# A change to a kernel

A Trainium2 kernel in raw Bass. Each change is traced through the code before it is run; then its result is given, and at the end why.

## The inputs

From the reference program:

~~~python
kernel_name = 'mk_gps_d1_gnn_r8_bf3e38'
~~~

The reference program's inputs, by name, type and shape:

~~~text
x: float32 [1250, 768]
src: int32 [21250]
dst: int32 [21250]
L0_gnn_norm_g: float32 [768]
L0_gnn_norm_b: float32 [768]
L0_gnn_W1: float32 [768, 768]
L0_gnn_a_src1: float32 [4, 192]
L0_gnn_a_dst1: float32 [4, 192]
L0_gnn_b1: float32 [768]
L0_gnn_W2: float32 [768, 192]
L0_gnn_a_src2: float32 [2, 96]
L0_gnn_a_dst2: float32 [2, 96]
L0_gnn_b2: float32 [192]
L0_gnn_Wu: float32 [960, 768]
L0_gnn_bu: float32 [768]
L0_mix_qkv_w: float32 [768, 2304]
L0_mix_qkv_b: float32 [2304]
L0_mix_proj_w: float32 [768, 768]
L0_mix_proj_b: float32 [768]
L0_mix_fc1_w: float32 [768, 3072]
L0_mix_fc1_b: float32 [3072]
L0_mix_fc2_w: float32 [3072, 768]
L0_mix_fc2_b: float32 [768]
L0_mix_ln1_w: float32 [768]
L0_mix_ln1_b: float32 [768]
L0_mix_ln2_w: float32 [768]
L0_mix_ln2_b: float32 [768]
L0_ffn_router_w: float32 [4, 768]
L0_ffn_router_b: float32 [4]
L0_ffn_w1: float32 [4, 768, 1536]
L0_ffn_b1: float32 [4, 1536]
L0_ffn_w2: float32 [4, 1536, 768]
L0_ffn_b2: float32 [4, 768]
L0_ffn_ln_g: float32 [768]
L0_ffn_ln_b: float32 [768]
~~~

## The kernel

This version passes the check below. Parts that the changes do not touch are left out, as marked.

~~~python
from contextlib import ExitStack
import concourse.bass as bass
from concourse import mybir
N = 1250
D = 768
TP = 125
NT = N // TP
CH = 418
NCH = 3
NS = CH * NCH
CHUNKS = ((0, 416), (416, 416), (832, 418))
UP_CHUNKS = ((0, 448), (448, 448), (896, 354))
CP = 448
P = 128
KT = D // P
HD2 = D // 2
# ... lines 17 to 23 left out
H2, C2 = 2, 96
# ... lines 25 to 46 left out
        self.eng, self.sem, self.n = eng, sem, 0
    def link(self, ins):
        ins.then_inc(self.sem, 1)
        self.n = self.n + 1
        self.eng.wait_ge(self.sem, self.n)
# ... lines 52 to 54 left out
VC = {}
_c = 0
for _name, _k in VROWS + VROWS2 + [("gnn_b2", 2), ("eps5", 1), ("eps8", 1), ("big", 1), ("tiny", 1)]:
    VC[_name] = _c
    _c += _k
NV = _c
NV1 = sum(k for _, k in VROWS)
NV2 = sum(k for _, k in VROWS2)
PG_WU, PG_W1, PG_W2, PG_WB, PG_KV, PG_Q, PG_PJ, PG_MLP = 0, 6, 12, 14, 16, 28, 34, 40
NRAW = 3
def kv_page(g, k):
    return PG_KV + KT * g + k
def up_page(group, b):
    return PG_MLP + 2 * BEFORE[group] + b
# ... lines 69 to 75 stand in the diff
SIZES = MLP_SIZES + sum(EXP_SIZES, ())
ALL_GROUPS = len(SIZES)
BEFORE = [sum(SIZES[:g]) for g in range(ALL_GROUPS + 1)]
FIRSTS = (0, MLP_GROUPS)
LASTS = (MLP_GROUPS - 1, ALL_GROUPS - 1)
def expert_group(e, g):
    return MLP_GROUPS + sum(len(s) for s in EXP_SIZES[:e]) + g
def block_of(group, b):
    layer = 0 if group < MLP_GROUPS else MLP_GROUPS if group < expert_group(1, 0) else expert_group(1, 0)
# ... lines 85 to 116 left out
    last = (t + 1) * TP - 1
# ... lines 118 to 132 left out
    last = (t + 1) * TP - 1
# ... lines 134 to 144 left out
def gps_layer(nc, A, out):
    ctx = ExitStack()
    with ctx:
# ... lines 148 to 178 left out
        def sem(name):
            name = kept.get(name, (name, 0))[0]
            if name not in sems:
                sems[name] = ctx.enter_context(nc.semaphore(name))
            return sems[name]
        def at(name, value):
            return sem(name), value + kept.get(name, (name, 0))[1]
        def sb(name, shape, dt, stack=ctx):
            return stack.enter_context(nc.sbuf_tensor(name, shape, dt))
# ... lines 188 to 200 left out
        ident = sb("ident", [P, P], fp32)
# ... lines 202 to 204 left out
        V = sb("V", [P, NV], fp32)
# ... lines 206 to 210 left out
        S = sb("S", [TP, NT, 8], fp32)
# ... lines 212 to 226 left out
        raw = [sb(f"raw{q}", [P, D], fp32) for q in range(NRAW)]
# ... lines 228 to 266 left out
        RM = area([("iota", [TP, NS], fp16), ("identb", [TP, TP], bf16), ("Zs", [TP, 2 * CH + TP], bf16)]
# ... lines 268 to 275 left out
                  + [(f"mds{q}", [TP, N], fp32) for q in range(2)],
# ... lines 277 to 280 left out
                  [(f"h{k}{b}", [P, N], f32r) for b in range(2) for k in ("h", "l")] + [("tr0", [P, CP], fp32)]
                  + [(f"T_{k}", [P, HW, CP], f32r) for k in ("hi1", "lo1", "hi2")],
                  [(f"h{k}{b}_", [P, N], f32r) for b in range(2) for k in ("h", "l")] + [("tr0_", [P, CP], fp32)]
                  + [(f"h{k}", [P, N], f32r) for k in ("h2", "l2", "h3")])
# ... lines 285 to 292 stand in the diff
                  + [(f"T_{k}", [P, HW, CP], f32r) for k in ("lo2", "hi3", "lo3")] + [("cp0", [P, CP], fp32)],
                  pages("dw_", range(2)) + [("b2r_", [TP, D], fp32), ("tr1_", [P, CP], fp32), ("tr2_", [P, CP], fp32)]
                  + pages("dw", range(2, 4)) + [("hl3", [P, N], f32r)],
                  pages("dw__", range(2)) + [("b2r__", [TP, D], fp32), ("tr1__", [P, CP], fp32), ("tr2__", [P, CP], fp32)]
                  + [("T_lo2_", [P, HW, CP], f32r), ("qs0", [P, HW, CP], fp32), ("qs1", [P, HW, CP], fp32)],
                  pages("dw___", range(2)) + [("b2r___", [TP, D], fp32), ("tr1___", [P, CP], fp32), ("tr2___", [P, CP], fp32)]
                  + [("xq0", [P, HW, CP], fp32), ("xq1", [P, HW, CP], fp32)])
        RE = area([("c0w", [P, D], fp32), ("c0", [TP, D], fp32), ("a1", [TP, 2, D], fp32), ("bu", [TP, D], fp32),
                   ("xu0", [TP, D], fp32), ("xu1", [TP, D], fp32), ("fx", [P, KT, TP], fp32), ("xu2", [TP, D], fp32)],
# ... lines 302 to 308 stand in the diff
                     ("n_hi", [P, KT, P], f32r), ("n_lo", [P, KT, P], f32r)],
                  [(f"uw_{k}{u}", [P, KT, P], f32r) for u in range(4) for k in ("hi", "lo")]
                  + [("m_e", [P, CP], fp32), ("m_n", [P, CP], fp32)],
                  [(f"x2s{q}", [TP, D], fp32) for q in range(3)] + [(f"ftx{q}", [P, KT, TP], fp32) for q in range(2)]
# ... lines 313 to 317 left out
        wu, w1, wq, wp, dw = (page_list(*a) for a in ((RW, "wu"), (RM, "w1"), (RM, "wq"), (RW, "wp"), (RW, "dw", 4)))
        kvw = [page_list(RM, "kv0"), page_list(RW, "kv1")]
        wbp, uw = page_list(RE, "wb", H2), page_list(RE, "uw", 4)
        hb_hi = [RM[f"hh{b}"] for b in range(4)]
        hb_lo = [RM["hl0"], RM["hl1"], RM["hl2"], RW["hl3"]]
        tr = [RM["tr0"], RW["tr1"], RW["tr2"]]
        T_hi, T_lo = [RM["T_hi1"], RM["T_hi2"], RW["T_hi3"]], [RM["T_lo1"], RW["T_lo2"], RW["T_lo3"]]
        qs = [RW["qs0"][:], RW["qs1"][:]]
# ... lines 326 to 333 left out
        pa = ctx.enter_context(nc.psum_tensor("pa", [P, 4, 512], fp32))
        pb = ctx.enter_context(nc.psum_tensor("pb", [P, 4, 512], fp32))
# ... lines 336 to 339 left out
        def vcol(name, k, parts=P):
            if isinstance(k, int):
                return V[0:parts, VC[name] + k:VC[name] + k + 1]
            return V[0:parts, ds(k + VC[name], 1)]
# ... lines 344 to 361 left out
        def apply_banks(r):
            return ((pb[:, 2, :], pb[:, 3, :]), (pa[:, 0, :], pa[:, 3, :]))[r % 2]
        def project_slot(t):
            return (pb[0:TP, 0:2, 0:HD2], pa[0:TP, 1:3, 0:HD2])[t % 2]
        def q_slot(r):
            return (r - QLAST + 2) % QRING
        def down_slot(group, t):
            if group == LASTS[0]:
                return wide(pa, t % 2)
            return wide((pa, pa, pb, pb)[t % 4], t % 2)
        def down_before(group, t):
            if group == LASTS[0]:
                return NT * group + t - 2
            return NT * group + t - 4 if t >= 4 else NT * (group - 1) + (8, 9, 6, 7)[t]
        def edge_sums(t):
            return pb if t == 1 else pa
# ... lines 378 to 384 stand in the diff
            return (range(4), range(4, KT))[part]
        def columns(t):
            return slice(t * TP, (t + 1) * TP)
        def six(bank4, bank2, m, parts=P, n=TP):
# ... lines 389 to 391 left out
        def _(sp):
            vst = RM["t0_0"]
            for v, name, signal in ((1, "dst", "e_in"), (0, "src", "s_in")):
                sp.dma_start(RM["ei"][:, v, :], A[name].rearrange("(r e) -> r e", e=EPAIR)).then_inc(sem(signal), 16)
            r = 0
            for name, k in VROWS:
                sp.dma_start(vst[r:r + k, 0:P], A[name][0:k * P].rearrange("(r p) -> r p", p=P)).then_inc(sem("v_in"), 16)
                r += k
            r = 0
# ... lines 401 to 407 stand in the diff
                if i >= NRAW:
                    sp.wait_ge(*at("bw_split", i - NRAW + 1))
                for dst, src in srcs:
                    sp.dma_start(dst, src).then_inc(sem(f"bw_in{i % NRAW}"), 16)
            for n in range(3):
                for t in X_LOADS[n]:
                    tile_dma(sp, TOK[:, t, :], x_t[t], f"x_in{n}")
                if n == 1:
                    for k in range(3, KT):
                        rows_page(PG_WU + k, A["gnn_Wu"][0:D, :], k)
            sp.dma_start(rb[:], A["ffn_router_b"].rearrange("(a n) -> a n", a=1)).then_inc(sem("rb_in"), 16)
            tile_dma(sp, RE["a1"][:, 0, :], A["gnn_a_src1"].rearrange("h c -> (h c)").partition_broadcast(TP), "a1_in")
            tile_dma(sp, RE["a1"][:, 1, :], A["gnn_a_dst1"].rearrange("h c -> (h c)").partition_broadcast(TP), "a1_in")
# ... lines 421 to 426 left out
            for t in range(NT):
# ... lines 428 to 437 left out
                if t == XFIRST + 1:
                    for k in range(3):
                        rows_page(PG_W1 + k, A["gnn_W1"], k)
# ... lines 441 to 445 left out
            tile_dma(sp, edge_rows(0)[:], md_d[0], "md_in0")
            w2s = A["gnn_W2"].rearrange("(k p) n -> p k n", p=P)
            for k in range(2):
                i, n = PG_W2 + k, (4, 2)[k]
# ... lines 450 to 456 stand in the diff
                if L >= 2:
                    l2, p = divmod(L - 2, NT)
                    sp.wait_ge(*at("at_mn", (STEPS1 + H2 * (p + 1)) if l2 else H1 * (p + 1)))
                tile_dma(sp, edge_rows(L)[:], md_d[t], f"md_in{s}")
            def kv_load(g, k):
                i = kv_page(g, k)
                rows = A["mix_qkv_w"].rearrange("(k p) n -> k p n", p=P)[k]
                page_load(i, (raw[i % NRAW][:, 0:HD2], rows[:, D + g * HD2:D + (g + 1) * HD2]),
                          (raw[i % NRAW][:, HD2:D], rows[:, 2 * D + g * HD2:2 * D + (g + 1) * HD2]))
# ... lines 466 to 470 left out
            for v, name in enumerate(("gnn_a_src2", "gnn_a_dst2")):
                tile_dma(sp, RE["a2"][:, 2 * v:2 * v + 2, :].rearrange("p h c -> p (h c)"), A[name].rearrange("h c -> (h c)").partition_broadcast(TP), "a2_in")
# ... lines 473 to 539 left out
            def quarter_in(s):
                sp.wait_ge(*at("up_mm", PROD0[LAST_PAIR[s]] + 7))
                for h in range(2):
                    sp.dma_start(RW[f"xq{h}"][:], xq_d[h]).then_inc(sem("xq_in"), 16)
# ... lines 544 to 557 left out
            sp.wait_ge(*at("up_mm", PROD0[MLP_GROUPS]))
            sp.wait_ge(*at("h_lo", JOB0[MLP_GROUPS]))
            for e in range(EXP):
                sp.dma_start(RE["pre"][:, e, :].rearrange("p (k n) -> p k n", k=KT), w1e[:, e, :, 0:P]).then_inc(sem("pre_in"), 16)
            for t in range(NT):
                sp.wait_ge(*at("dn_acc", NT * (MLP_GROUPS - 1) + t + 1))
# ... lines 564 to 566 left out
            for e in range(TOPK):
                ei_ = eis[e]
                for g in range(len(EXP_SIZES[e])):
# ... lines 570 to 574 left out
                    if e + g == 0:
                        sp.wait_ge(*at("c_sum", 3 * PAIRS[MLP_GROUPS]))
# ... lines 577 to 604 left out
        def _(pe):
            def token_tile(slot, t, blocks, weights, pages_=None, between=lambda k: None):
                cols = columns(t)
                for k, ((xh_, xl_), (wh_, wl_)) in enumerate(zip(blocks, weights)):
                    if pages_ is not None and t == 0:
                        pe.wait_ge(*at("bw_split", pages_[k] + 1))
# ... lines 611 to 616 left out
            def six_transposes(bank4, bank2, src):
                for m in range(KT):
                    last = nc.tensor.transpose(six(bank4, bank2, m), src[:, m * P:(m + 1) * P], ident[0:TP, 0:TP])
# ... lines 620 to 624 left out
            for k in range(2):
                last = nc.tensor.matmul(pb[0:NT, 2, k * P:k * P + NEP], RM["cmm"][:, k, :], ident[0:NEP, 0:NEP], start=True, stop=True)
            last.then_inc(sem("e_bb"), 1)
            pe.wait_ge(*at("s_f", 1))
            for v in range(2):
                for half in range(2):
                    last = nc.tensor.transpose(pb[0:TP, 1, (2 * v + half) * EW:(2 * v + half) * EW + NEP],
                                               RM["ef"][:, v, half * TP:(half + 1) * TP], ident[0:NEP, 0:NEP])
            last.then_inc(sem("e_tr"), 1)
            pe.wait_ge(*at("v_in", 16 * (len(VROWS) + len(VROWS2) + 1)))
# ... lines 635 to 641 stand in the diff
            nc.tensor.matmul(pb[0:1, 3, 32:32 + NT], RM["bc"][:, 2:3], tri[:], start=True, stop=True).then_inc(sem("e_row"), 1)
            turns = {}
            def turns_of(t):
                if t < NT:
# ... lines 646 to 649 left out
            def edge_counts(t):
                acc = edge_sums(t)
                if t == 1:
                    pe.wait_ge(*at("v_cp", 1))
# ... lines 654 to 716 left out
            def half_tile(n, used=0):
                c, t = unit(n)
                cols, bank = columns(t), pb[0:TP, 2 + n % 2, 0:HD2]
                for k, ((xh_, xl_), (wh_, wl_)) in enumerate(zip(X, w1)):
                    if n == 0:
                        pe.wait_ge(*at("bw_split", PG_W1 + k + 1))
# ... lines 723 to 756 left out
            def weights_back_part(s, part):
                i = STEPS1 + s
                if part:
                    pe.wait_ge(*at("at_ex", i + 1))
                    nc.tensor.transpose(pb[0:TP, 2 + s, 0:TP], sm[i % 3][:, columns(NT - 1)], ident[0:TP, 0:TP]).then_inc(sem(f"tb{s}"), 1)
# ... lines 762 to 813 left out
            def second_layer(t):
                pe.wait_ge(*at("o1_lo", t + 1))
                pe.wait_ge(*at("bw_split", PG_W2 + 2))
# ... lines 817 to 819 left out
            def layer_products(t, blocks):
                for m in blocks:
                    for x_, n in ((RX["o1h"], 2 * C1), (RX["o1l"], C1)):
                        last = nc.tensor.matmul(layer_bank(t)[:, 0:n], x_[:, m, 0:TP], RE[f"w2c{m // 4}"][:, m % 4, 0:n],
                                                start=(m == 0 and n == 2 * C1), stop=(m == KT - 1), skip_group_check=True)
                return last
            def spread2(t):
                pe.wait_ge(*at("g2_s", t + 1))
                pe.wait_ge(*at("h2_ev", t + 1))
                spread_columns(layer_bank(t), S2[:, t, :], H2).then_inc(sem("ssb2_mm"), 1)
            def out2_back(t):
                pe.wait_ge(*at("at_n", STEPS1 + H2 * (t + 1)))
# ... lines 832 to 850 stand in the diff
            spread(2 * NT - 1)
            weights_back(1)
            gather(0)
            pe.wait_ge(*at("ssb_ev", 2 * NT))
# ... lines 855 to 892 left out
            def mix_back(t):
# ... lines 894 to 896 left out
                six_transposes(pa[:, 1, :], pa[:, 2, :], normed(t)[:]).then_inc(sem("xm_tr"), 1)
# ... lines 898 to 926 left out
            def q_job(r):
# ... lines 928 to 931 left out
                for kk in range(KT):
                    if r == 0:
                        pe.wait_ge(*at("bw_split", PG_Q + kk + 1))
# ... lines 935 to 1008 left out
            def up_job(group, b, c, j):
                o, n = UP_CHUNKS[c]
                wh_, wl_ = uw[slot_of(group, b)]
                pe.wait_ge(*at("bw_split", up_page(group, b) + 1))
# ... lines 1013 to 1029 left out
            def half_product(bank, slot, half, right, fresh):
                wh_, wl_ = uw[slot]
                xh_, xl_ = right
# ... lines 1033 to 1045 left out
            def seven_products(group):
# ... lines 1047 to 1052 left out
                pe.wait_ge(*at("bw_split", up_page(group, 1) + 1))
# ... lines 1054 to 1096 left out
            def norm_transposes(t):
                if t == NT - 1:
                    pe.wait_ge(*at("dn_acc", NT * MLP_GROUPS - 1))
# ... lines 1100 to 1102 left out
                    scaled_sums(pa[:, 0, :], t).then_inc(sem("y_sum"), 1)
# ... lines 1104 to 1128 left out
            pe.wait_ge(*at("up_act", JOB0[MLP_GROUPS]))
# ... lines 1130 to 1153 left out
        def _(pool):
            ch = Chain(pool, sem("pool_chain"))
# ... lines 1156 to 1196 left out
            def split(i, hi, lo, src):
                pool.wait_ge(*at(f"bw_in{i % NRAW}", page_landed(i)))
                ch.link(g_.tensor_copy(hi, src))
                g_.tensor_tensor(lo, src, hi.bitcast(fp32), ALU.subtract).then_inc(sem("bw_split"), 1)
            def split_page(i, pair):
                split(i, pair[0][:], pair[1][:], raw[i % NRAW][:])
# ... lines 1203 to 1206 left out
            g_.memset(RX["G2"][:, :, :, C2:C2 + 1], 1.0).then_inc(sem("g2_one"), 1)
            pool.wait_ge(*at("sn", 2))
            pool.wait_ge(*at("ssb_mm", 2 * NT))
            for k in range(2):
                pool.wait_ge(*at("at_st", 3 + 2 * k))
                i, n = PG_W2 + k, (4, 2)[k]
                w = RE[f"w2c{k}"]
                split(i, w[:, :, 0:C1], w[:, :, C1:2 * C1], raw[i % NRAW][:, 0:n * C1].rearrange("p (k n) -> p k n", n=C1))
# ... lines 1215 to 1221 stand in the diff
            for q in range(2):
                last = g_.memset(RT[f"vt{q}"][:, :, P:P + 2], 1.0)
            last.then_inc(sem("vt_one"), 1)
# ... lines 1225 to 1235 left out
            for k in range(KT):
                split_page(PG_Q + k, wq[k])
# ... lines 1238 to 1248 left out
            g_.tensor_tensor(RE["n_lo"][:], KVf[:, :, 0:P], RE["n_hi"][:].bitcast(fp32), ALU.subtract).then_inc(sem("mats"), 1)
# ... lines 1250 to 1261 left out
            def pair_split(group):
                n = 2 * PAIRS[group]
                r1, r2 = [raw[up_page(group, b) % NRAW] for b in range(2)]
                for s, r in enumerate((r1, r2)):
                    i = up_page(group, s)
                    pool.wait_ge(*at("up_mm", slot_before(group, s)))
                    pool.wait_ge(*at(f"bw_in{i % NRAW}", page_landed(i)))
                    ch.link(g_.tensor_copy(uw[s][0][:], blocks_view(r[:])))
                    g_.tensor_tensor(uw[s][1][:], blocks_view(r[:]), uw[s][0][:].bitcast(fp32), ALU.subtract).then_inc(sem("s_split"), 1)
# ... lines 1271 to 1276 left out
                for s, r in ((2, r1), (3, r2)):
                    pool.wait_ge(*at("up_mm", slot_before(group, s)))
                    ch.link(g_.tensor_copy(uw[s][0][:], blocks_view(r[:])))
                    g_.tensor_tensor(uw[s][1][:], blocks_view(r[:]), uw[s][0][:].bitcast(fp32), ALU.subtract).then_inc(sem("bw_split"), 1)
# ... lines 1281 to 1300 left out
            for g in range(1, ALL_GROUPS):
                if g == MLP_GROUPS:
# ... lines 1303 to 1305 left out
                    pool.wait_ge(*at("bw_split", up_page(g, 0) + 1))
# ... lines 1307 to 1316 left out
        def _(act):
            A_ = nc.scalar.activation
            ch = Chain(act, sem("act_chain"))
            for k in range(3):
                i = PG_WU + k
                act.dma_start(raw[i % NRAW][:], A["gnn_Wu"][k * P:(k + 1) * P, :]).then_inc(sem(f"bw_in{i % NRAW}"), 16)
            act.wait_ge(*at("s_in", 16))
            A_(RM["ef"][:, 0, :], RM["ei"][:, 0, :], ACT.Copy).then_inc(sem("s_f"), 1)
            act.wait_ge(*at("e_tr", 1))
            A_(RM["ec"][:, 0:4 * EW].rearrange("p (v n) -> p v n", v=4)[:, :, 0:NEP],
               pb[0:TP, 1, 0:4 * EW].rearrange("p (v n) -> p v n", v=4)[:, :, 0:NEP], ACT.Copy).then_inc(sem("e_ec"), 1)
            def page_high(i, hi, **kw):
                act.wait_ge(*at(f"bw_in{i % NRAW}", page_landed(i)))
                A_(hi[:], raw[i % NRAW][:], **kw).then_inc(sem("bw_hi"), 1)
            for k in range(3):
                page_high(PG_WU + k, wu[k][0], func=ACT.Copy)
# ... lines 1333 to 1339 stand in the diff
                for n, dst in enumerate((X_hi[:, :, columns(u)], RE["fx"][:])):
                    if n and u:
                        act.wait_ge(*at("x_lo", u))
                    A_(dst[:, 0:4, :], pb[:, 3, 0:4 * TP].rearrange("p (m n) -> p m n", m=4), ACT.Copy)
                    last = A_(dst[:, 4:6, :], pb[:, 2, 0:2 * TP].rearrange("p (m n) -> p m n", m=2), ACT.Copy)
                last.then_inc(sem("x_ev"), 1)
            act.wait_ge(*at("v_cp", 1))
            def moments_of(u):
                junk = RE["c0"][:]
                act.wait_ge(*at(*x_landed(u)))
                ch.link(A_(junk, TOK[:, u, :], ACT.Copy, accum_out=st[:, u, 0, 0:1]))
                ch.link(A_(mv[:, u, 0:1], st[:, u, 0, 0:1], ACT.Copy, scale=-1.0 / D))
                ch.link(A_(junk, TOK[:, u, :], ACT.Square, bias=mv[:, u, 0:1], accum_out=st[:, u, 0, 1:2]))
                A_(mv[:, u, 1:2], st[:, u, 0, 1:2], ACT.Copy, scale=1.0 / D).then_inc(sem("ln_mv"), 1)
            for u in range(2):
                moments_of(u)
            for t in range(NT):
                tiles = ln_tiles(t)
                if tiles:
                    a, b = tiles[0], tiles[-1] + 1
                    act.wait_ge(*(at("ln_mv", b) if b <= ACT_MOMENTS else at("ln_ag", b - ACT_MOMENTS)))
                    A_(ve[:, 0, a:b], mv[:, a:b, 1], ACT.Sqrt, bias=eps["eps5"]).then_inc(sem("ln_sd"), 1)
                if t == 8:
                    act.wait_ge(*at("ln_v", 1))
                    A_(ve[:, 2, :], ve[:, 1, :], ACT.Sqrt, bias=eps["eps5"])
                    A_(ve[:, 3, :], ve[:, 1, :], ACT.Sqrt, bias=eps["eps8"]).then_inc(sem("ln_sd"), 1)
# ... lines 1366 to 1372 left out
                A_(t0[:].rearrange("p (c n) -> p c n", c=NCH), edge_sums(t)[0:TP, 0:NCH, 0:CH], ACT.Copy).then_inc(sem("e_sb"), 1)
# ... lines 1374 to 1379 left out
                A_(t0[:, 0:N], t0[:, 0:N], ACT.Ln, bias=V[0:TP, VC["tiny"]:VC["tiny"] + 1]).then_inc(sem("e_ln"), 1)
                if tiles:
                    act.wait_ge(*at("ln_rs", ln_group(t)))
                    for u in tiles:
                        A_(TOK[:, u, :], TOK[:, u, :], ACT.Identity, scale=rs[:, 0, u:u + 1], bias=nm[:, u:u + 1]).then_inc(sem("ln_xn"), 1)
# ... lines 1385 to 1387 left out
            for k in range(KT):
                if k == 3:
                    x_out(NT - 1)
                    for m in range(3, KT):
                        i = PG_W1 + m
                        act.wait_ge(*at("bw_split", i - NRAW + 1))
                        act.dma_start(raw[i % NRAW][:], A["gnn_W1"][m * P:(m + 1) * P, :]).then_inc(sem(f"bw_in{i % NRAW}"), 16)
# ... lines 1395 to 1400 left out
            A_(w2(RE["c0"][:]), pa[0:TP, 2:4, 0:HD2], ACT.Copy).then_inc(sem("c0_ev"), 1)
# ... lines 1402 to 1409 left out
            def above(i):
# ... lines 1411 to 1414 left out
                A_(rr(i)[:], src, ACT.Relu, scale=-(1 - NEG) / NEG, bias=s_dst(i)).then_inc(sem("at_r"), 1)
            def above_part(s, part):
                i, cols = STEPS1 + s, part_of(part)
# ... lines 1418 to 1421 left out
            def weights_part(s, part):
                i, cols = STEPS1 + s, part_of(part)
                new, old, ratio = nb[:, i % 4:i % 4 + 1], rden[:, 4 + s:5 + s], rden[:, 6 + s:7 + s]
                if part:
# ... lines 1426 to 1428 left out
                    A_(sm[i % 3][:, cols], sm[i % 3][:, cols], ACT.Exp, bias=new).then_inc(sem("at_ex"), 1)
# ... lines 1430 to 1432 left out
                A_(sm[i % 3][:, cols], sm[i % 3][:, cols], ACT.Exp, bias=old).then_inc(sem(f"xa{s}"), 1)
# ... lines 1434 to 1437 left out
            def least_above(i):
                j = i % 4
                act.wait_ge(*at("at_mn", i + 1))
                A_(nb[:, 4 + j:5 + j], mx[:, j:j + 1], ACT.Relu, scale=-(1 - NEG) / NEG, bias=s_dst(i)).then_inc(sem("at_r1"), 1)
            def minus_max(i):
                j = i % 4
                act.wait_ge(*at("at_r1", i + 1 if i < STEPS1 else i - 1))
                A_(nb[:, j:j + 1], nb[:, 4 + j:5 + j], ACT.Identity, scale=-1.0, bias=mx[:, j:j + 1]).then_inc(sem("at_nb"), 1)
            def weights(i):
# ... lines 1447 to 1449 left out
                A_(sm[i % 3][:], sm[i % 3][:], ACT.Exp, bias=nb[:, j:j + 1]).then_inc(sem("at_ex"), 1)
            def back_out(i):
# ... lines 1452 to 1454 left out
                A_(RX[f"PT{i % 2}"][:, 0:4 * TP], pa[0:TP, 0, 0:4 * TP], ACT.Copy).then_inc(sem("at_e0"), 1)
            def divided(i):
# ... lines 1457 to 1464 left out
                A_(dst, src, ACT.Identity, scale=rden[:, j:j + 1]).then_inc(sem("at_n"), 1)
# ... lines 1466 to 1472 left out
            def last_high(part):
# ... lines 1474 to 1476 left out
                for m in blocks_of(part):
                    last = A_(RX["o1h"][:, m, 0:TP], six(pb[:, 2, :], pb[:, 3, :], m), ACT.Identity, bias=vcol("gnn_b1", m))
                last.then_inc(sem("o1_hi"), 1)
            def h2_out(t):
                act.wait_ge(*at("h2_mm", t + 1))
                A_(RX["G2"][:, t, :, 0:C2], layer_bank(t)[:, C1:2 * C1].rearrange("p (g n) -> p g n", g=H2), ACT.Copy).then_inc(sem("h2_lo"), 1)
            def scores2_out(t):
                act.wait_ge(*at("ssb2_mm", t + 1))
                A_(RX["ssb2"][:, :, columns(t)], layer_bank(t)[:, 0:H2 * TP].rearrange("p (h n) -> p h n", h=H2), ACT.Copy,
                   scale=-NEG).then_inc(sem("ssb2_ev"), 1)
            def out2_high(t):
                act.wait_ge(*at("o2_tr", t + 1))
# ... lines 1489 to 1495 stand in the diff
                scores_out(n)
                if n == NT - 1:
                    act.wait_ge(*at("ssb_ev", NT))
# ... lines 1499 to 1560 left out
            def norm_scale(t):
                act.wait_ge(*at(*normed_in(t)))
                A_(normed(t)[:], normed(t)[:], ACT.Copy, scale=rs[:, 2, t:t + 1]).then_inc(sem("xs_a"), 1)
# ... lines 1564 to 1608 left out
            def q_parts(r):
# ... lines 1610 to 1614 left out
                A_(RE[f"qr{r % 2}"][:, 0:w], pb[:, r % 2, 0:w], ACT.Relu, bias=vcol("mix_qkv_b", m)).then_inc(sem("q_e"), 1)
            def z_out(r):
# ... lines 1617 to 1620 left out
                A_(RE[f"zb{r % 2}"][:, 0:w], apply_banks(r)[1][:, 0:w], ACT.Copy).then_inc(sem("z_cp"), 1)
# ... lines 1622 to 1627 left out
            def root(tag, t, name, first=0):
                act.wait_ge(*at(f"{tag}_ag", t + 1 - first))
                A_(ve[:, 3, t:t + 1], mv[:, t, 1:2], ACT.Sqrt, bias=eps[name]).then_inc(sem(f"{tag}_sd"), 1)
            def normal(tag, t, out_, in_):
                act.wait_ge(*at(f"{tag}_rs", t + 1))
                A_(out_, in_, ACT.Identity, scale=rs[:, 0, t:t + 1], bias=nm[:, t:t + 1]).then_inc(sem(f"{tag}_xh"), 1)
# ... lines 1634 to 1671 left out
            def job_out(group, n, func, bias, src):
# ... lines 1673 to 1681 left out
                A_(z, z if src is None else src, ACT.Identity if func == "mish" else func, bias=bias(b)).then_inc(sem("up_act"), 1)
            def high_part(s, out_, in_, ready):
                act.wait_ge(*at("t_st", T_STEPS * s + ready))
                A_(out_, in_, ACT.Copy).then_inc(sem("t_hi"), 1)
            def up(group, func, bias):
# ... lines 1687 to 1693 left out
                for s, last in enumerate(LASTS):
                    if group == last:
                        act.wait_ge(*at("xq_in", 32 * s + 32))
                        for h in range(2):
                            A_(quarter(0, 1)[h], RW[f"xq{h}"][:], ACT.Copy).then_inc(sem("t_hi"), 1)
# ... lines 1699 to 1706 left out
            def pair_out(group, func, bias):
                i, p = PAIRS[group], PROD0[group]
                def keep(q, n):
                    A_(cp[q], pb[:, 0, 0:CP], ACT.Copy).then_inc(sem("u_cp"), 1)
# ... lines 1711 to 1745 left out
            A_(uw[0][0][:], RE["pre"][:, ds(first, 1), :].rearrange("p e (k n) -> p (e k) n", k=KT), ACT.Copy).then_inc(sem("pre_hi"), 1)
# ... lines 1747 to 1766 left out
            def spread_of(t):
                act.wait_ge(*at("f_mean", t + 1))
                A_(RE["sq"][:], TK[:, t, :], ACT.Square, bias=mv[:, t, 0:1], accum_out=st[:, t, 0, 1:2]).then_inc(sem("f_sq"), 1)
                act.wait_ge(*at("f_sq", t + 1))
                A_(ve[:, 3, t:t + 1], st[:, t, 0, 1:2], ACT.Sqrt, scale=1.0 / D, bias=eps["eps5"]).then_inc(sem("f_sd"), 1)
# ... lines 1772 to 1776 left out
        def _(dve):
# ... lines 1778 to 1846 left out
            def edge_table(t):
                mds = RM[f"mds{t % 2}"]
                dve.wait_ge(*at("e_ln", t + 1))
                v.tensor_tensor(mds[:], mds[:], RM[f"t0_{t % 2}"][:, 0:N], ALU.subtract).then_inc(sem("e_md"), 1)
# ... lines 1851 to 1854 left out
            def page_low(i, pair, gain=1.0):
                dve.wait_ge(*at("bw_hi", i + 1))
                v.scalar_tensor_tensor(out=pair[1][:], in0=raw[i % NRAW][:], scalar=gain, in1=pair[0][:].bitcast(fp32),
                                       op0=ALU.mult, op1=ALU.subtract).then_inc(sem("bw_split"), 1)
# ... lines 1859 to 1891 left out
            def gained_page(k):
                i = PG_W1 + k
                dve.wait_ge(*at("bw_hi", i + 1))
                if k == 0:
                    dve.wait_ge(*at("zsel_ok", 1))
                    v.tensor_scalar(RE["c0w"][:], raw[i % NRAW][:], vcol("gnn_norm_b", k), None, ALU.mult).then_inc(sem("c0_w"), 1)
# ... lines 1898 to 1952 left out
            def masked_part(s, part):
                i, cols = STEPS1 + s, part_of(part)
# ... lines 1955 to 1963 left out
            def minus_max(s, part):
                i = STEPS1 + s
                low = mx[:, i % 4:i % 4 + 1] if part else mx[:, 4 + s:5 + s]
# ... lines 1967 to 1970 left out
            def slopes_part(s, part):
                i, cols = STEPS1 + s, part_of(part)
# ... lines 1973 to 1975 left out
                                       op0=ALU.mult, op1=ALU.add).then_inc(sem("at_st" if part else f"sa{s}"), 1)
            def back_out_part(s, part):
# ... lines 1978 to 1985 left out
                v.tensor_copy(dst[:, 4 * TP:8 * TP], pa[0:TP, 1, 0:4 * TP]).then_inc(sem("at_ev"), 1)
                dve.wait_ge(*at("at_tr", 3 * i + 3))
                v.tensor_copy(dst[:, columns(NT - 2)], pa[0:TP, 2, 0:TP]).then_inc(sem("at_ev"), 1)
            def denominator_of_both(s):
# ... lines 1990 to 1994 left out
                v.reciprocal(rden[:, i % 4:i % 4 + 1], both_parts(s)[:, C2:C2 + 1]).then_inc(sem("at_rd"), 1)
# ... lines 1996 to 1999 left out
                                       ).then_inc(sem("at_st"), 1)
            def back_out(i):
                if i >= 2:
                    dve.wait_ge(*at("at_o", i - 1))
                for q, (a, b) in enumerate(GROUPS):
                    if q:
                        dve.wait_ge(*at("at_tr", 3 * i + q + 1))
                        v.tensor_copy(RX[f"PT{i % 2}"][:, a * TP:b * TP], pa[0:TP, q, 0:(b - a) * TP]).then_inc(sem("at_ev"), 1)
# ... lines 2008 to 2025 left out
            def scores2(t):
                rows = RX["G2"][:, t, :, 0:C2]
                dve.wait_ge(*at("h2_lo", t + 1))
                v.tensor_tensor(rows, layer_bank(t)[:, 0:C1].rearrange("p (g n) -> p g n", g=H2), rows, ALU.add).then_inc(sem("h2_ev"), 1)
# ... lines 2030 to 2032 left out
                for k in range(2):
                    for h in range(H2):
                        last = v.scalar_tensor_tensor(out=RX["pr2"][:, 2 * k + h, :], in0=RX["G2"][:, t, h, 0:C2], scalar=1.0,
# ... lines 2036 to 2038 left out
                        last.then_inc(sem("g2_s"), 1)
                if t >= NT - 2:
                    last.then_inc(sem("g2_d"), 1)
# ... lines 2042 to 2049 stand in the diff
                dve.wait_ge(*at("wb_mm", t + 1))
                dve.wait_ge(*at(f"xw_in{t % 3}", 32 * (t // 3 + 1)))
                v.tensor_tensor(w2(xw[:]), pb[0:TP, 0:2, 0:HD2], w2(xw[:]), ALU.add).then_inc(sem("xg_ev"), 1)
            for n in range(2 * NT):
# ... lines 2054 to 2117 left out
            def split_tile(t, ft, ready, done):
                cols = columns(t)
                dve.wait_ge(*at(ready, t + 1))
                ch.link(v.tensor_copy(X_hi[:, :, cols], ft))
                v.tensor_tensor(X_lo[:, :, cols], ft, X_hi[:, :, cols].bitcast(fp32), ALU.subtract).then_inc(sem(done), 1)
# ... lines 2123 to 2133 left out
            for n in range(2 * NT):
# ... lines 2135 to 2147 left out
                if n == NT:
                    dve.wait_ge(*at("kvp", NT))
                    v.tensor_copy(RT["KVf"][:, 0:3, :], pa[:, 3, 0:3 * (P + 2)].rearrange("p (m n) -> p m n", m=3)).then_inc(sem("kvf"), 1)
            dve.wait_ge(*at("kvp", 2 * NT))
            v.tensor_copy(RT["KVf"][:, 3:6, :], pa[:, 0, 0:3 * (P + 2)].rearrange("p (m n) -> p m n", m=3)).then_inc(sem("kvf"), 1)
            def queries(r):
# ... lines 2154 to 2161 left out
                v.tensor_tensor(ql, qe, qh.bitcast(fp32), ALU.subtract).then_inc(sem("q_lo"), 1)
            def denominators(c):
# ... lines 2164 to 2171 left out
                v.tensor_tensor(zl, zr, zh.bitcast(fp32), ALU.subtract).then_inc(sem("z_ok"), 1)
            def attended(r):
# ... lines 2174 to 2179 left out
                v.tensor_tensor(X_lo[:, m, o:o + w], at_, X_hi[:, m, o:o + w].bitcast(fp32), ALU.subtract).then_inc(sem("att"), 1)
# ... lines 2181 to 2223 left out
            def hidden(group, mish=None, hook=lambda n: None):
                i = PAIRS[group]
                for n, (b, c) in enumerate(up_order(group)):
# ... lines 2227 to 2229 left out
                    if seven(group) and n == 0:
# ... lines 2231 to 2233 left out
                        if group == FIRSTS[0] + PLAIN:
                            dve.wait_ge(*at("bu_in", 64))
                            v.tensor_tensor(RW["b2r"][:], RW["b2r"][:], RZ["spare"][0:TP, :], ALU.add).then_inc(sem("mb_add"), 1)
# ... lines 2237 to 2261 left out
                    v.tensor_tensor(hb_lo[b][:, o:o + w], z, hb_hi[b][:, o:o + w].bitcast(fp32), ALU.subtract).then_inc(sem("h_lo"), 1)
# ... lines 2263 to 2282 left out
            def graph_bias(group):
                for t in range(3 * PAIRS[group], min(3 * PAIRS[group] + 3, NT)):
                    dve.wait_ge(*at("mb_add", 1))
                    dve.wait_ge(*at("dn_acc", NT * (group - 1) + t + 1))
                    v.tensor_tensor(TK[:, t, :], TK[:, t, :], RW["b2r"][:], ALU.add).then_inc(sem("mb_add"), 1)
            def out_bias(group):
                first = 3 * (PAIRS[group] - PAIRS[MLP_GROUPS])
                for t in range(first, min(first + 3, NT)):
                    dve.wait_ge(*at("b2_add", 2))
                    dve.wait_ge(*at("dn_acc", NT * (group - 1) + t + 1))
                    v.tensor_tensor(TK[:, t, :], TK[:, t, :], RW["b2r"][:], ALU.add).then_inc(sem("b2_add"), 1)
            def quarter_sums(s, n):
# ... lines 2295 to 2298 left out
                def made(out_, x_, y_, op=ALU.subtract):
                    v.tensor_tensor(out_, x_, y_, op).then_inc(sem("t_st"), 1)
# ... lines 2301 to 2359 left out
            for t in range(NT):
                dve.wait_ge(*at("dn_acc", NT * (MLP_GROUPS - 2) + t + 1))
# ... lines 2362 to 2364 left out
                dve.wait_ge(*at("dn_acc", NT * (MLP_GROUPS - 1) + t + 1))
# ... lines 2366 to 2383 left out
            v.tensor_tensor(rt[0:1, 16:17], rt[0:1, 9:10], rt[0:1, 8:9], ALU.subtract).then_inc(sem("r_d"), 1)
# ... lines 2385 to 2387 left out
            v.scalar_tensor_tensor(out=uw[0][1][:], in0=RE["pre"][:, ds(first, 1), :].rearrange("p e (k n) -> p (e k) n", k=KT), scalar=1.0,
                                   in1=uw[0][0][:].bitcast(fp32), op0=ALU.mult, op1=ALU.subtract).then_inc(sem("bw_split"), 1)
# ... lines 2390 to 2407 left out
            def expert(e, mish):
                for g in range(len(EXP_SIZES[e])):
                    grp = expert_group(e, g)
                    hidden(grp, mish, bias_row if e + g == 0 else early_offsets if grp == ALL_GROUPS - 1 else sums_in_jobs(grp))
                    if grp < ALL_GROUPS - 1:
                        for t in range(NT):
                            if e + g:
                                dve.wait_ge(*at("dn_acc", NT * (grp - 1) + t + 1))
                            if seven(grp) and t == 0:
                                dve.wait_ge(*at("b2_add", 2 + min(3 * (PAIRS[grp + 1] - PAIRS[MLP_GROUPS]), NT)))
# ... lines 2418 to 2465 left out
~~~

## The check

Each version is built for the chip and then run in the instruction-level simulator with its race detector on. The run must end, and the outputs must be finite and agree with the reference within bounds. A version can fail by a data race, a semaphore race, a deadlock, NaN or inf, wrong values, a read of memory that it has not written, or a refusal by the build. The simulator fills memory that was never written with NaN and refuses most reads of bytes that still belong to an earlier tile. The race detector takes semaphore waits and drains, with what follows from them, as order. Queue order serves between TensorE's matmuls and transposes, except in the row-tile case below; on another engine it does not order a compute instruction's write after an earlier compute instruction's read, whatever the distance. It also counts as data races, when nothing orders them, two engines on one PSUM bank and 32-partition quadrant, reads included; two matmuls from different row tiles of one tiling mode into one bank and quadrant; and two Pool instructions in which different Q7 cores both read or both write the same 16 partitions, the cores being counted from each operand's start partition. A wait on an engine's compute instruction covers its earlier compute instructions. Most reads of SBUF or PSUM bytes last written under another tensor's name are refused, padding included.

## Change 1, to the kernel above

~~~diff
--- before.py
+++ after.py
@@ -69,7 +69,7 @@
 def down_page(group, k):
     return PG_MLP + 2 * BEFORE[group] + SIZES[group] + k
 def page_loads(i):
-    return 2 if PG_KV <= i < PG_Q else 0 if i == up_page(MLP_GROUPS, 0) else 1
+    return 2 if PG_KV <= i < PG_Q or i == PG_WB + 1 else 0 if i == up_page(MLP_GROUPS, 0) else 1
 def page_landed(i):
     return 16 * sum(page_loads(p) for p in range(i % NRAW, i + 1, NRAW))
 MLP_GROUPS = len(MLP_SIZES)
@@ -285,8 +285,8 @@
         RW = area(pages("wu", range(KT)),
                   [(f"sm{q}", [TP, N], fp32) for q in range(3)] + [("ssb", [TP, H1, N], fp32)],
                   [(f"sm{q}_", [TP, N], fp32) for q in range(3)] + [("out2_0", [TP, H2 * C2], fp32), ("out2_1", [TP, H2 * C2], fp32),
-                   ("o2h0", [C2, H2, TP + 1], f32r), ("o2l0", [C2, H2, TP + 1], f32r), ("o2h1", [C2, H2, TP + 1], f32r),
-                   ("o2l1", [C2, H2, TP + 1], f32r), ("xw0", [TP, D], fp32), ("xw1", [TP, D], fp32), ("xw2", [TP, D], fp32),
+                   ("o2h0", [P, TP + 1], f32r), ("o2l0", [P, TP + 1], f32r), ("o2h1", [P, TP + 1], f32r),
+                   ("o2l1", [P, TP + 1], f32r), ("o2b0", [P, TP + 1], f32r), ("o2b1", [P, TP + 1], f32r), ("xw0", [TP, D], fp32), ("xw1", [TP, D], fp32), ("xw2", [TP, D], fp32),
                    ("gap", [TP, 200], fp32), ("xs2", [TP, D], fp32), ("xs3", [TP, D], fp32)],
                   pages("kv1", range(KT)), pages("wp", range(KT)),
                   pages("dw", range(2)) + [("b2r", [TP, D], fp32), ("tr1", [P, CP], fp32), ("tr2", [P, CP], fp32)]
@@ -302,7 +302,7 @@
                   [("c0w_", [P, D], fp32), ("c0_", [TP, D], fp32), ("a1_", [TP, 2, D], fp32), ("pr", [TP, 4, C1], fp32),
                    ("mdE", [TP, N], fp32)],
                   [("a2", [TP, 4, C2], fp32), ("w2c0", [P, 4, 2 * C1], f32r), ("w2c1", [P, 2, 2 * C1], f32r)]
-                  + [(f"wb_{h}{k}", [C2, D], f32r) for k in range(H2) for h in ("hi", "lo")] + [("rr1", [TP, N], fp32)],
+                  + [(f"wb_{h}{k}", [P, D], f32r) for k in range(H2) for h in ("hi", "lo")] + [("rr1", [TP, N], fp32)],
                   [(f"{k}{q}", [P, CH], fp32) for k in ("qe", "qr", "zb", "at") for q in range(2)]
                   + [("zr", [NHEAD, CH], fp32)] + [(f"z{q}", [P, CH], f32r) for q in range(2)]
                   + [ ("kd", [P, KT, NHEAD], fp32), ("kd_hi", [P, KT, NHEAD], f32r), ("kd_lo", [P, KT, NHEAD], f32r),
@@ -378,7 +378,9 @@
         def graph_slot(u):
             return wide(pa if u >= NT - XFIRST - 1 and (u - NT + XFIRST) % 2 else pb, 0)
         def out2_bank(t):
-            return (pb[0:C2, 2, :], pa[0:C2, 0, :])[t == NT - 1]
+            return (pb[:, 2, :], pa[:, 0, :])[t == NT - 1]
+        def out2_columns(g):
+            return (P, H2 * C2 - P)[g], slice(g * P, (P, H2 * C2)[g])
         def layer_bank(t):
             return (pb[0:TP, 1, :], pa[0:TP, 3, :])[t == NT - 1]
         def blocks_of(part):
@@ -401,7 +403,7 @@
             for name, k in VROWS2:
                 sp.dma_start(vst[r:r + k, P:2 * P], A[name].rearrange("e (r p) -> (e r) p", p=P)).then_inc(sem("v_in"), 16)
                 r += k
-            sp.dma_start(vst[0:2, 2 * P:2 * P + C2], A["gnn_b2"].rearrange("(r p) -> r p", p=C2)).then_inc(sem("v_in"), 16)
+            sp.dma_start(vst[0:1, 2 * P:2 * P + H2 * C2], A["gnn_b2"].rearrange("(a n) -> a n", a=1)).then_inc(sem("v_in"), 16)
             def rows_page(i, W, k, c=0):
                 page_load(i, (raw[i % NRAW][:], W.rearrange("(k p) n -> k p n", p=P)[k, :, c:c + D]))
             def page_load(i, *srcs):
@@ -450,7 +452,8 @@
                 page_load(i, (raw[i % NRAW][:, 0:n * C1].rearrange("p (k n) -> p k n", n=C1), w2s[:, 4 * k:4 * k + n, :]))
             def wb_load(k):
                 i = PG_WB + k
-                page_load(i, (raw[i % NRAW][0:C2, :], A["gnn_Wu"][D + k * C2:D + (k + 1) * C2, :]))
+                n, cols = out2_columns(k)
+                page_load(i, *[(raw[i % NRAW][r:r + n, :], A["gnn_Wu"][D + cols.start:D + cols.stop, :]) for r in range(0, P, n)])
             wb_load(0)
             def count_loads(L):
                 t, s = L % NT, L % 2
@@ -635,7 +638,10 @@
             vst = RM["t0_0"]
             nc.tensor.transpose(pb[:, 0, 0:NV1], vst[0:NV1, 0:P], ident[0:NV1, 0:NV1])
             nc.tensor.transpose(pb[:, 0, P:P + NV2], vst[0:NV2, P:2 * P], ident[0:NV2, 0:NV2])
-            nc.tensor.transpose(pb[0:C2, 0, 2 * P:2 * P + 2], vst[0:2, 2 * P:2 * P + C2], ident[0:2, 0:2]).then_inc(sem("v_tr"), 1)
+            for g in range(H2):
+                n, cols = out2_columns(g)
+                last = nc.tensor.transpose(pb[0:n, 0, 2 * P + g:2 * P + g + 1], vst[0:1, 2 * P + cols.start:2 * P + cols.stop], ident[0:1, 0:1])
+            last.then_inc(sem("v_tr"), 1)
             pe.wait_ge(*at("e_bc", 1))
             nc.tensor.matmul(pb[0:1, 3, 0:NT], RM["bc"][:, 0:1], ident[0:NT, 0:NT], start=True, stop=True)
             nc.tensor.matmul(pb[0:1, 3, 16:16 + NT], RM["bc"][:, 2:3], ident[0:NT, 0:NT], start=True, stop=True)
@@ -832,19 +838,19 @@
                 if 0 < t < NT - 1:
                     pe.wait_ge(*at("o2_lo", t))
                 for g in range(H2):
-                    last = nc.tensor.transpose(out2_bank(t)[:, g * P:g * P + TP], RW[f"out2_{t % 2}"][:, g * C2:(g + 1) * C2], ident[0:TP, 0:TP])
+                    n, cols = out2_columns(g)
+                    last = nc.tensor.transpose(out2_bank(t)[0:n, g * P:g * P + TP], RW[f"out2_{t % 2}"][:, cols], ident[0:TP, 0:TP])
                 last.then_inc(sem("o2_tr"), 1)
             def out2_wu(t):
                 pe.wait_ge(*at("o2_lo", t + 1))
                 pe.wait_ge(*at("bw_split", PG_WB + H2))
                 if t:
                     pe.wait_ge(*at("xg_ev", t))
-                for g in range(H2):
-                    xh_, xl_ = RW[f"o2h{t % 2}"], RW[f"o2l{t % 2}"]
-                    for n, (x_, w_) in enumerate(((xh_, wbp[g][0]), (xh_, wbp[g][1]), (xl_, wbp[g][0]))):
-                        for c in range(2):
-                            last = nc.tensor.matmul(pb[0:TP, c, 0:HD2], x_[:, g, 0:TP], w_[:, c * HD2:(c + 1) * HD2],
-                                                    start=(g == 0 and n == 0), stop=(g == H2 - 1 and n == 2))
+                xh_, xl_, both = (RW[f"o2{k}{t % 2}"] for k in ("h", "l", "b"))
+                (ah_, al_), (bh_, bl_) = wbp
+                for n, (x_, w_) in enumerate(((xh_, ah_), (xh_, al_), (xl_, ah_), (both, bh_), (both, bl_))):
+                    for c in range(2):
+                        last = nc.tensor.matmul(pb[0:TP, c, 0:HD2], x_[:, 0:TP], w_[:, c * HD2:(c + 1) * HD2], start=(n == 0), stop=(n == 4))
                 last.then_inc(sem("wb_mm"), 1)
             pe.wait_ge(*at("g_one", 1))
             weights_back(0)
@@ -1215,7 +1221,13 @@
             for k in range(H2):
                 pool.wait_ge(*at("at_st", 10 + 3 * k))
                 i = PG_WB + k
-                split(i, wbp[k][0][:], wbp[k][1][:], raw[i % NRAW][0:C2, :])
+                n = out2_columns(k)[0]
+                if n < P:
+                    pool.wait_ge(*at("bw_split", PG_WB + k))
+                    ch.link(g_.memset(wbp[k][1][n:P, :].bitcast(fp32), 0.0))
+                pool.wait_ge(*at(f"bw_in{i % NRAW}", page_landed(i)))
+                ch.link(g_.tensor_copy(wbp[k][0][:], raw[i % NRAW][:]))
+                g_.tensor_tensor(wbp[k][1][0:n, :], raw[i % NRAW][0:n, :], wbp[k][0][0:n, :].bitcast(fp32), ALU.subtract).then_inc(sem("bw_split"), 1)
             for k in range(KT):
                 split_page(kv_page(0, k), kvw[0][k])
             pool.wait_ge(*at("at_o", STEPS1))
@@ -1333,7 +1345,10 @@
             act.wait_ge(*at("v_tr", 1))
             A_(V[:, 0:NV1], pb[:, 0, 0:NV1], ACT.Copy)
             A_(V[:, NV1:NV1 + NV2], pb[:, 0, P:P + NV2], ACT.Copy)
-            A_(V[0:C2, VC["gnn_b2"]:VC["gnn_b2"] + 2], pb[0:C2, 0, 2 * P:2 * P + 2], ACT.Copy).then_inc(sem("v_cp"), 1)
+            for g in range(H2):
+                n = out2_columns(g)[0]
+                last = A_(V[0:n, VC["gnn_b2"] + g:VC["gnn_b2"] + g + 1], pb[0:n, 0, 2 * P + g:2 * P + g + 1], ACT.Copy)
+            last.then_inc(sem("v_cp"), 1)
             eps = {name: V[0:TP, VC[name]:VC[name] + 1] for name in ("eps5", "eps8")}
             def x_out(u):
                 act.wait_ge(*at("x_tr", u + 1))
@@ -1489,7 +1504,8 @@
                 if t >= 2:
                     act.wait_ge(*at("wb_mm", t - 1))
                 for g in range(H2):
-                    last = A_(RW[f"o2h{t % 2}"][:, g, 0:TP], out2_bank(t)[:, g * P:g * P + TP], ACT.Identity, bias=vcol("gnn_b2", g, C2))
+                    n = out2_columns(g)[0]
+                    last = A_(RW[f"o2{'hb'[g]}{t % 2}"][0:n, 0:TP], out2_bank(t)[0:n, g * P:g * P + TP], ACT.Identity, bias=vcol("gnn_b2", g, n))
                 last.then_inc(sem("o2_hi"), 1)
             A_(gate[:, 3:4], V[:, VC["eps5"]:VC["eps5"] + 1], ACT.Exp)
             for n in range(2 * NT - 1):
@@ -2042,8 +2058,10 @@
             def out2_low(t):
                 dve.wait_ge(*at("o2_hi", t + 1))
                 for g in range(H2):
-                    last = v.scalar_tensor_tensor(out=RW[f"o2l{t % 2}"][:, g, 0:TP], in0=out2_bank(t)[:, g * P:g * P + TP], scalar=vcol("gnn_b2", g, C2),
-                                                  in1=RW[f"o2h{t % 2}"][:, g, 0:TP].bitcast(fp32), op0=ALU.add, op1=ALU.subtract)
+                    n = out2_columns(g)[0]
+                    low = RW[f"o2b{t % 2}"][n:2 * n, 0:TP] if g else RW[f"o2l{t % 2}"][:, 0:TP]
+                    last = v.scalar_tensor_tensor(out=low, in0=out2_bank(t)[0:n, g * P:g * P + TP], scalar=vcol("gnn_b2", g, n),
+                                                  in1=RW[f"o2{'hb'[g]}{t % 2}"][0:n, 0:TP].bitcast(fp32), op0=ALU.add, op1=ALU.subtract)
                 last.then_inc(sem("o2_lo"), 1)
             def graph_out(t):
                 xw = RW[f"xw{t % 3}"]
~~~

### Trace

1. Hunks in order.
 - `page_loads`: page `PG_WB + 1` = 15 counts two loads (`bw_in0`).
 - `RW` area: `o2h/o2l` go from four [96, 2, 126] tiles to six [128, 126] tiles, with new `o2b0/o2b1`; the `xw` and `xs` tiles move.
 - `RE` area: the `wb_` tiles go from 96 to 128 partitions.
 - `out2_bank` covers all partitions; new `out2_columns`.
 - SP: `gnn_b2` DMA into one row; `wb_load` with one or two sources.
 - PE: bias transposes, out2 transposes, `out2_wu` with five products.
 - Pool: the WB split, with a memset and an extra wait.
 - ACT: copies to `V`, then `out2_high`. DVE: `out2_low`.

2. Column map. H2*C2 = 192. `out2_columns(0)` = (128, 0:128) and `out2_columns(1)` = (64, 128:192). Together they cover the 192 columns once each.

3. Bias. The DMA writes `vst[0:1, 256:448]` and raises `v_in` once, as before, so the PE wait `len(VROWS) + len(VROWS2) + 1` still matches. The row fits `t0_0`, which holds at least N = 1250 columns. The transposes turn [1,128] into `pb[0:128,0,256]` and [1,64] into `pb[0:64,0,257]`. Both start at row 0, so they use no second row tile. ACT copies exactly those partitions to `V`. Column 1 of `gnn_b2` is unwritten from partition 64 up; is it read? The readers are `vcol("gnn_b2", g, n)` with n = 64 for g = 1, so it is not. `v_tr` and `v_cp` sit on the last instruction, which covers the earlier ones.

4. DMA pages. For k = 0, `range(0, 128, 128)` gives one load of Wu rows D..D+127. For k = 1, `range(0, 128, 64)` gives two loads, both of rows D+128..D+191, at partitions 0 and 64. Each source increments `bw_in0` by 16, and `page_loads(15)` = 2. The conditional parses as `2 if (KV range or i == 15) else ...`. Page 18 is next in slot 0, and `page_landed(18)` includes page 15's 32, so later targets follow. The wait needs the full total, as the Trainium skill's DMA page requires for landed data. `page_load` first waits for `bw_split` 13, after which page 12's raw data is free.

5. Pool split. For k = 0, n = 128: full copy, then full subtract, giving `bw_split` 15. For k = 1, `pool.wait_ge(*at("bw_split", PG_WB + k))` waits for 15, then memsets `wbp[1][1][64:128]`. That operand starts at partition 64, so its cores are counted from there, and cores 0..3 write partitions that cores 4..7 wrote for page 14. Is this a Pool race? The GPSIMD page warns that consecutive Pool instructions are no barrier. The wait for 15 requires page 14's subtract to have completed, and `ch.link` completes the memset before the copy starts at partition 0. Both sides are closed. Can another increment meet the 15? Pages 0..13 give 14, and the fifteenth is page 14's own.

6. The memset runs before the `bw_in` wait, so does it overwrite live RE bytes earlier than before? C1 = 192. `wb_lo1` lies at 1536 + 6144 + 3072 + 3*3072 = 19968..23040. Earlier tenants there are the tail of `mdE` (15360..20360), `xu1` (18432..21504) and `fx` (21504..24504). `lo0` (13824..16896) already lands on `mdE` after `at_st` 10, and the memset has `at_st` 13. DVE's work on `fx` precedes the DVE steps that raise `at_st`. `xu1` also lies under `hi1`, which is gated by the same 13 and the DMA. No earlier tenant appears exposed; the precise `mdE` and `xu1` schedules are in unprinted lines.

7. Is the memset's operand legal? Pool writes SBUF, 64 partitions from 64, as fp32 zero through `.bitcast(fp32)` on an f32r tile. Zero has the same bits in both. The Trainium skill does not say that a matmul operand's writer must carry the f32r dtype, so a builder check here cannot be shown.

8. RW bytes. `out2_0/1` fill 15072..16608. After: h0 16608, l0 17120, h1 17632, l1 18144, b0 18656, b1 19168..19672. `xw0` moves from 20704 to 19680, `xw1` 22752, `xw2` 25824..28896, `xs2` 29696, `xs3` 32768..35840. This group shrinks by 1024 bytes, so space is safe.

9. Against the previous tenant `ssb` (heads at 15072, 20072, 25072, 30072): `xw0` now also touches head 0, and `xs2` also touches the end of head 2. Both are earlier heads than those each already needed. If head order is ascending, the old waits cover them; that order is in unprinted lines.

10. Against the next tenant, `kv1` pages every 3072 bytes: `xw0` meets 18432..24576 before and after, `xw1` 21504..27648, and `xw2` 24576..30720, while `xs2` now also meets 27648..30720 and `xs3` also 30720..33792. A further difference exists: `lo2` (15360..18432) used to meet `o2h0` and `o2l0`, and now also meets `o2h1` and part of `o2l1`, read for tile 9. It already met `out2_1`, transposed for tile 9, and the next tile `hi3` already met `o2l1`. The gate of the `kv1` splits is among the unprinted lines, so nothing shows a fault.

11. PSUM. `out2_bank(t)[0:128, 0:125]` and `[0:64, 128:253]` are both fully written by transposes of [125,128] and [125,64]. The bank gains quadrant 3. Other printed users of these banks, such as `pb[0:TP, 2 + s, 0:TP]` and `pa[0:TP, 0, ...]`, already span all four quadrants, so ordering by instruction already covered the first three. The next tile's transposes wait for `o2_lo` t, except tile 9's, which go to the other bank.

12. High and low parts. ACT writes `o2h[0:128]` and `o2b[0:64]`. DVE waits for `o2_hi`, then writes `o2l[:]` and `o2b[64:128]` from PSUM 0:64, `V` 0:64 and `o2b` 0:64. Is an output at partition 64 with inputs at 0 legal? The vector page treats output and input start quadrants separately, and only makes a changed quadrant hold. Its hang rule needs two SBUF tensor inputs in different quadrants; here one is PSUM and the other starts at 0, as does the scalar. Only one tensor input is PSUM.

13. Reuse. Trip t = 0 writes slot 0, t = 1 slot 1. At t = 2 ACT waits for `wb_mm` 1, so PE has finished slot 0. DVE follows ACT. At t = 9 ACT waits for 8, which is tile 7, the last user of slot 1. PE waits for `o2_lo` t+1, which implies ACT's half too.

14. Arithmetic. Products are xh·ah, xh·al, xl·ah for columns 0..127. `both`·`bh_` = xh·wh + xl·wh, since hi is duplicated at both halves. `both`·`bl_` = xh·wl + xl·0, since rows 64..127 are the memset zero. These are the same three terms. Start is at n = 0 and stop at n = 4 in each of banks 0 and 1; columns 0:TP are written in every x tile, and K = 128 is fully written in every operand.

15. Weighing. No printed line leads to a fault. The riskiest new access is the Pool memset starting at partition 64, closed by the `bw_split` wait before it and `ch.link` after it. The residue is the unprinted gate on `kv1` over `o2h1`, and any builder rule on the bitcast zero. The forecast is a pass.

Verdict before the run: it passes the check (chance of passing: 83 in 100).

### Result

The version passed the check. It also gave the right result on a Trainium2 chip.

## Why change 1 passed

A near version failed with a data race:

~~~text
RaceCondition: Serialization hazard (Pool instruction with Q7 core 4 writing SBUF partitions 64-79 then Pool instruction with Q7 core 0 writing SBUF partitions 64-79): the earlier instruction is Pool instruction #44 and engine Pool is only synchronized with Pool instructions through #43 when the current instruction issues; two Q7 cores both reading, or both writing, the same 16 SBUF partitions at the same time can corrupt data and hang the Pool engine (seen on trn2 hardware). Make the Pool engine wait for the earlier instruction's completion before it issues the current one.
Earlier instruction:
[cut]
~~~

From that version to this one:

~~~diff
--- before.py
+++ after.py
@@ -1224,5 +1224,6 @@
                 n = out2_columns(k)[0]
                 if n < P:
-                    g_.memset(wbp[k][1][n:P, :].bitcast(fp32), 0.0)
+                    pool.wait_ge(*at("bw_split", PG_WB + k))
+                    ch.link(g_.memset(wbp[k][1][n:P, :].bitcast(fp32), 0.0))
                 pool.wait_ge(*at(f"bw_in{i % NRAW}", page_landed(i)))
                 ch.link(g_.tensor_copy(wbp[k][0][:], raw[i % NRAW][:]))
~~~

The easiest place to break is the new memset of `wbp[k][1][n:P, :]` for k = 1, n = 64. The message states the deciding rule: two Q7 cores must not write the same 16 partitions unless Pool has waited for the earlier instruction. Cores are counted from the operand's start partition. In the memset, core 0 therefore writes 64-79. In page 14's full-height subtract, which starts at partition 0, core 4 writes 64-79.

Between them the near version has waits on `at_st` only, and no wait on a Pool instruction. Its message fits: core 4 writing, then core 0, with Pool synchronized through #43 and not #44. The ids are not mapped to lines. Likely #43 is page 14's copy, which `ch.link` covers, and #44 its subtract.

`pool.wait_ge(*at("bw_split", PG_WB + k))` waits for 15, the increment on that subtract, so it is complete before the memset. The following copy starts at partition 0 and has the reverse clash, core 0 then core 4. `ch.link` around the memset closes that one; a version with only the first wait was not run. The GPSIMD page agrees that consecutive Pool instructions are no barrier between cores.

The trace in hindsight. Step 5 decided it: it counted the memset's cores from partition 64, set cores 0..3 against page 14's cores 4..7, and closed both sides with the `bw_split` wait of 15 and `ch.link`. The pass settles step 7's doubt about the builder and the bitcast zero. For the checked run it also settles the left-out gates: the `mdE`, `xu1` and `fx` schedules in step 6, the head order in step 9, and the `kv1` split gate over `o2h1` in step 10. Step 6's placing of the `fx` work and step 9's head order rested on unprinted lines, as did step 9's count of four heads.

To carry over. When a Pool instruction on a partition slice that does not start at 0 is put between full-height Pool instructions, recount the Q7 cores from each operand's start and check for a completion wait on both sides of it.
